# A change to a kernel

A Trainium2 kernel in raw Bass. Each change is traced through the code before it is run; then its result is given, and at the end why.

## The inputs

From the reference program:

~~~python
kernel_name = 'mk_early_fusion_embed_d1_tok_img512_r4_e080c5'
~~~

The reference program's inputs, by name, type and shape:

~~~text
x: float32 [16, 32, 32, 29]
x_txt: int32 [16, 77]
L0_tok_W: float32 [29, 128]
L0_txt_pos_table: float32 [512, 128]
L0_txt_nest_table: float32 [16, 128]
L0_txt_seg_table: float32 [8, 128]
L0_txt_W: float32 [384, 128]
L0_attn_kernel: float32 [24, 128, 64]
L0_attn_head_kernel: float32 [512, 128]
L0_ffn_ln_scale: float32 [128]
L0_ffn_ln_bias: float32 [128]
L0_ffn_shared_in_w: float32 [512, 128]
L0_ffn_shared_out_w: float32 [128, 256]
L0_ffn_shared_out_b: float32 [128]
L0_ffn_expert_in_w: float32 [512, 128]
L0_ffn_expert_out_weight: float32 [8, 128, 256]
L0_ffn_expert_out_bias: float32 [8, 128]
L0_ffn_group_gate_w: float32 [2, 128]
L0_ffn_expert_gate_w: float32 [8, 128]
L0_ffn_group_bias: float32 [2]
L0_ffn_expert_bias: float32 [8]
~~~

## The kernel

This version passes the check below. Parts that the changes do not touch are left out, as marked.

~~~python
from contextlib import ExitStack
import numpy as np
import concourse.bass as bass
from concourse import mybir
from concourse.alu_op_type import AluOpType as ALU
F32 = mybir.dt.float32
F32R = mybir.dt.float32r
I32 = mybir.dt.int32
ACT = mybir.ActivationFunctionType
AX = mybir.AxisListType
P = 128
B, HW, F = 16, 1024, 29
TXT = 77
T = HW + TXT
TP = T + 1
IMG = HW // P
NT = IMG + 1
TW = NT * P
D = 128
H, DH = 8, 64
PAIRS = H // 2
CHUNK = 368
CHUNKS = [(0, CHUNK), (CHUNK, CHUNK), (2 * CHUNK, TP - 2 * CHUNK)]
NC = len(CHUNKS)
STEPS = NC * NT
ALL = PAIRS * STEPS
GW = 3 * P
E, EG, HID = 8, 4, 256
KC = HID // P
HALF = H * DH // 2
EPS = 1e-5
NEST, SEG = 16, 8
LANES = 4
SB = 3
NP = 3
PROJ = [4 + j for j in range(NT)]
STATS, TURN, GATE, WEIGHTS = 13, 18, 22, 25
EMBED = 59
MAXROW = 23
STORE = 102
PAUSE = ("pause",)
DIV = 4
def rows(t):
    return P if t < IMG else TXT
def queries(j):
    return P if j < IMG else TP - IMG * P
LOAD = {"v": (48, 0, 36), "qk": (48, 95, 130), "max": (16, 50, 0), "maxrow": (10, 50, 0), "sum": (65, 0, 36),
        "proj": (88, 20, 0), "turn1": (30, 50, 50), "turn2": (30, 0, 50), "gate": (60, 180, 0),
        "count": (30, 0, 50), "up": (48, 60, 20), "upx": (48, 60, 36), "shared": (66, 20, 0),
        "expert": (135, 155, 0), "turnx": (20, 0, 40), "embed": (90, 70, 0)}
STEP = (130, 0, 70)
JOB = {"invert": 63, "scale": 45, "split": 50, "statistics": 90, "moments": 130, "rank": 200, "weights": 200}
EVEN_MAX, EVEN_V, EVEN_POST = (0, 1, 0), (1, 0, 0), (1, 0.5, 0)
def projections(p):
    return [("qk", p, "kq"[n % 2], n // 2) for n in range(2 * NC)]
def maxima(p):
    units, first_need, seen = [], {}, set()
    for n in range(1, 2 * NC):
        c0, cw = CHUNKS[(n - 1) // 2]
        new = [("max", p, i, j, c) for i in range(2) for j in range(NT) for c in range(n // 2 + 1)
               if j * P + queries(j) <= c0 + cw and (i, j, c) not in seen]
        seen |= {u[2:] for u in new}
        first_need[new[0]] = projections(p)[0 if n == 1 else n:n + 1]
        units += new
    return units, first_need
def load(u):
    return LOAD["upx" if u[0] == "up" and u[2:] == (1, u[3], 1) else u[0]]
def plan(attn, post, prep):
    at = [[] for _ in range(ALL)]
    used = [list(STEP) if attn else [0, 0, 0] for _ in range(ALL)]
    def job(s, name):
        used[s][1] += JOB[name]
    def put(s, u):
        at[s].append(u)
        used[s] = [a + b for a, b in zip(used[s], load(u))]
        if u[0] == "sum":
            for part in range(DIV):
                job(s + 1 + part, "invert")
            job(s + 1 + DIV, "scale")
        if load(u) == LOAD["upx"]:
            job(s + 2, "split")
    def fill(units, first, last, weights):
        def weighted(loads):
            return sum(w * x for w, x in zip(weights, loads))
        def place(level):
            s, backlog, places = first, 0, []
            for u in units:
                while s <= last and (u == PAUSE or weighted(used[s]) + backlog >= level):
                    backlog = max(0, backlog + weighted(used[s]) - level)
                    s += 1
                    if u == PAUSE:
                        break
                if s > last:
                    return None
                if u != PAUSE:
                    places.append((s, u))
                    backlog += weighted(load(u))
            return places
        level = 50
        while place(level) is None:
            level += 2
        for s, u in place(level):
            put(s, u)
# ... lines 104 to 118 left out
    if prep:
# ... lines 120 to 125 left out
        for g in range(3):
            put(EMBED + 11 + g, ("turn1", g))
    for p in range(PAIRS):
        if (attn and p < PAIRS - 1) or (prep and p == PAIRS - 1):
            nxt = (p + 1) % PAIRS
            for n, u in enumerate(projections(nxt)):
                put(STEPS * p + n, u)
            fill(maxima(nxt)[0], STEPS * p + 3, STEPS * p + MAXROW - 1, EVEN_MAX)
            put(STEPS * p + MAXROW, ("maxrow", nxt))
    if attn:
        fill([("v", 1, j) for j in range(NT)], MAXROW, 2 * STEPS - 3, EVEN_V)
    if prep:
        fill([("v", 0, j) for j in range(NT)], EMBED + 15, ALL - 2, EVEN_V)
    if post:
        units = []
        for c in range(3):
            for path in (1, 0):
                units += [("up", c, path, k, half) for k in range(KC) for half in range(2)] + [PAUSE]
            for t in range(3 * c, 3 * c + 3):
                units += [("shared", t), ("expert", t, 0), ("expert", t, 1)]
        fill(units, WEIGHTS + 3, STORE - 2, EVEN_POST)
    return at
class Segment:
    def __init__(self, attn, post, prep, before):
        self.attn, self.post, self.prep = attn, post, prep
        self.ends = post
        self.at = plan(attn, post, prep)
        self.before = before
        self.uses = [0] * LANES
        self.bank, self.order = {}, {}
        n = 0
        for units in self.at:
            for u in units:
                k = n % LANES
                self.bank[u] = k
                self.uses[k] += 1
                self.order[u] = self.uses[k]
                n += 1
    def after(self, times):
        return [b + times * u for b, u in zip(self.before, self.uses)]
    def value(self, it, u):
        k = self.bank[u]
        return it * self.uses[k] + self.before[k] + self.order[u]
def fusion_kernel(nc, x, x_txt, tok_w, pos, nest, seg, txt_w, attn_w, head_w, ln_scale, ln_bias,
                  sh_in, sh_out, sh_out_b, ex_in, ex_out, ex_out_b, group_w, expert_w,
                  group_b, expert_b, pe_table, out):
    ctx = ExitStack()
    text_dram = nc.dram_tensor("text_rows", (B, TXT, D), F32, kind="Internal").ap()
    resid_dram = nc.dram_tensor("resid_rows", (B, P, NT * D), F32, kind="Internal").ap()
    def sb(stack, name, shape, dt=F32):
        return stack.enter_context(nc.sbuf_tensor(name, shape, dt))
    def sem(name):
        return ctx.enter_context(nc.semaphore(name))
    scores = ctx.enter_context(nc.psum_tensor("scores", [P, SB, 512], F32))
    o_ps = ctx.enter_context(nc.psum_tensor("o_ps", [P, 512], F32))
    work = ctx.enter_context(nc.psum_tensor("work", [P, LANES, 512], F32))
    ident = sb(ctx, "ident", [P, P])
    ones = sb(ctx, "ones", [P, DH])
    wqk_hi = sb(ctx, "wqk_hi", [P, 2, H, DH], F32R)
    wqk_lo = sb(ctx, "wqk_lo", [P, 2, H, DH], F32R)
    wv_hi = sb(ctx, "wv_hi", [P, H * DH], F32R)
    wv_lo = sb(ctx, "wv_lo", [P, H * DH], F32R)
    wo = sb(ctx, "wo", [P, PAIRS, D])
    up_hi = sb(ctx, "up_hi", [P, 2, 4, P], F32R)
    up_lo = sb(ctx, "up_lo", [P, 2, 4, P], F32R)
# ... lines 191 to 207 left out
    s_chain = sem("s_chain")
    with ExitStack() as tmp:
# ... lines 210 to 235 left out
        N_ZEROED = 4
        @block.gpsimd
        def _(pool):
            nc.gpsimd.memset(ident[:], 0.0).then_inc(s_pool, 1)
            pool.wait_ge(s_pool, 1)
            nc.gpsimd.affine_select(out=ident[:], in_=ident[:], compare_op=ALU.not_equal, fill=1.0,
                                    base=0, pattern=[[-1, P]], channel_multiplier=1).then_inc(s_pool, 1)
            nc.gpsimd.iota(iota_e[:], pattern=[[1, NEST]], base=0, channel_multiplier=0,
                           allow_small_or_imprecise_dtypes=True).then_inc(s_pool, 1)
        @block.sync
        def _(sp):
            sp.dma_start(tok_i[:], x_txt).then_inc(loaded, 16)
            sp.dma_start(pos_raw[:], pos[0:TXT, :]).then_inc(raw_loaded, 16)
            sp.dma_start(tab_raw[0:NEST, :], nest).then_inc(raw_loaded, 16)
            sp.dma_start(tab_raw[NEST:NEST + SEG, :], seg).then_inc(raw_loaded, 16)
            sp.dma_start(txt_wr[:], txt_w.rearrange("(a p) n -> p a n", p=P)).then_inc(raw_loaded, 16)
            sp.dma_start(gates_raw[0:2, :], group_w).then_inc(raw_loaded, 16)
            sp.dma_start(gates_raw[2:2 + E, :], expert_w).then_inc(raw_loaded, 16)
            sp.dma_start(in_raw[:, 0], sh_in.rearrange("(a p) n -> p a n", p=P)).then_inc(raw_loaded, 16)
            sp.dma_start(in_raw[:, 1], ex_in.rearrange("(a p) n -> p a n", p=P)).then_inc(raw_loaded, 16)
            sp.dma_start(out_raw[:, 0], sh_out).then_inc(raw_loaded, 16)
            sp.dma_start(out_raw[:, 1:], ex_out.rearrange("e p n -> p e n")).then_inc(raw_loaded, 16)
            sp.dma_start(attn_raw[:], attn_w.rearrange("a p n -> p a n")).then_inc(raw_loaded, 16)
            sp.dma_start(wo[:], head_w.rearrange("(a p) n -> p a n", p=P)).then_inc(raw_loaded, 16)
            sp.dma_start(ln_cols[:, 0:1], ln_scale.rearrange("(p a) -> p a", a=1)).then_inc(raw_loaded, 16)
            sp.dma_start(ln_cols[:, 1:2], ln_bias.rearrange("(p a) -> p a", a=1)).then_inc(raw_loaded, 16)
            sp.dma_start(gate_b[:, 0:2], group_b.rearrange("(a n) -> a n", a=1).broadcast_to((P, 2))).then_inc(raw_loaded, 16)
            sp.dma_start(gate_b[:, 2:2 + E], expert_b.rearrange("(a n) -> a n", a=1).broadcast_to((P, E))).then_inc(raw_loaded, 16)
            sp.wait_ge(zeroed, N_ZEROED)
            for q in range(4):
                sp.dma_start(bias_rows[32 * q:32 * q + E, q, :], ex_out_b).then_inc(raw_loaded, 16)
                sp.dma_start(bias_rows[32 * q + E:32 * q + E + 1, q, :],
                             sh_out_b.rearrange("(a n) -> a n", a=1)).then_inc(raw_loaded, 16)
                sp.dma_start(tok_blocks[32 * q:32 * q + F, q, :], tok_w).then_inc(raw_loaded, 16)
            sp.wait_ge(s_taken, 11)
            sp.dma_start(text_dram.rearrange("b t d -> t b d"), text_h[:]).then_inc(s_stored, 16)
            sp.wait_ge(s_stored, 16)
            sp.wait_ge(raw_loaded, 16 * 28)
# ... lines 274 to 277 left out
        NG = len(groups)
        @block.tensor
        def _(pe):
            pe.wait_ge(raw_loaded, 16 * 28)
            pe.wait_ge(s_pool, 2)
            nc.tensor.transpose(work[:, 0, 0:2 + E], gates_raw[:], ident[0:2 + E, 0:2 + E])
            nc.tensor.transpose(work[:, 0, 16:16 + TXT], pos_raw[:], ident[0:TXT, 0:TXT])
            nc.tensor.transpose(work[:, 0, 128:128 + NEST + SEG], tab_raw[:],
                                ident[0:NEST + SEG, 0:NEST + SEG]).then_inc(s_turned, 1)
            pe.wait_ge(s_dve, 1)
            nc.tensor.transpose(work[0:TXT, 1, 0:B], idx[:, 0, :], ident[0:B, 0:B])
            nc.tensor.transpose(work[0:TXT, 1, B:2 * B], idx[:, 1, :], ident[0:B, 0:B]).then_inc(s_turned, 1)
            pe.wait_ge(s_taken, 1)
            nc.tensor.matmul(work[0:TXT, 2, 0:D], pos_t[:], txt_wr[:, 0, :], start=True, stop=True)
            nc.tensor.matmul(work[0:NEST + SEG, 2, D:2 * D], tabs_n[:], txt_wr[:, 1, :], start=True, stop=False)
            nc.tensor.matmul(work[0:NEST + SEG, 2, D:2 * D], tabs_s[:], txt_wr[:, 2, :],
                             start=False, stop=True).then_inc(s_turned, 1)
            pe.wait_ge(s_taken, 3)
            for g in range(4):
                for i in range(4):
                    last = nc.tensor.transpose(work[0:NEST + SEG, g, i * TXT:(i + 1) * TXT],
                                               onehot[:, 4 * g + i, :], ident[0:TXT, 0:TXT])
                last.then_inc(s_turned, 1)
            for g in range(4):
                pe.wait_ge(s_taken, 4 + g)
                for i in range(4):
                    last = nc.tensor.matmul(work[0:TXT, g, i * D:(i + 1) * D],
                                            hot_t[:, 4 * g + i, :], rows24[:], start=True, stop=True)
                last.then_inc(s_turned, 1)
            for g, group in enumerate(groups):
                pe.wait_ge(s_taken, 8 + g)
                for i, (src, _) in enumerate(group):
                    last = nc.tensor.transpose(work[:, g % LANES, i * P:(i + 1) * P], src, ident[:])
                last.then_inc(s_turned, 1)
        @block.scalar
        def _(act):
            act.wait_ge(raw_loaded, 16 * 28)
            v = attn_raw[:].rearrange("p (h w) n -> p w h n", w=3)
            nc.scalar.copy(wqk_hi[:, 0], v[:, 0])
            nc.scalar.copy(wqk_hi[:, 1], v[:, 1])
            nc.scalar.copy(wv_hi[:].rearrange("p (h n) -> p h n", h=H), v[:, 2]).then_inc(s_hi, 1)
            for g, group in enumerate(groups):
                act.wait_ge(s_turned, 12 + g)
                w = work[:, g % LANES, :]
                if g < 2:
                    nc.scalar.copy(up_hi[:, g].rearrange("p a n -> p (a n)"), w).then_inc(s_hi, 1)
                    continue
                for i in range(len(group)):
                    m = 4 * (g - 2) + i
                    e, k = m // KC, m % KC
                    dst = down_sh[:, k, :] if e == 0 else down_hi[:, k, (e - 1) * D:e * D]
                    ins = nc.scalar.copy(dst, w[:, i * P:(i + 1) * P])
                ins.then_inc(s_hi, 1)
        @block.vector
        def _(dve):
# ... lines 333 to 338 left out
            def then(ins):
                done[0] += 1
                ins.then_inc(chain, 1)
                dve.wait_ge(chain, done[0])
            dve.wait_ge(loaded, 16)
            dve.wait_ge(zeroed, N_ZEROED)
# ... lines 345 to 384 left out
            for g in range(4):
                dve.wait_ge(s_turned, 8 + g)
                nc.vector.tensor_tensor(text_h[:, 4 * g:4 * g + 4, :],
                                        work[0:TXT, g, :].rearrange("p (a b) -> p a b", a=4),
                                        base[:].unsqueeze(1).broadcast_to((TXT, 4, D)), ALU.add).then_inc(s_taken, 1)
            for g, group in enumerate(groups):
                dve.wait_ge(s_hi, 2 + g)
# ... lines 392 to 396 left out
                for i in range(len(group)):
                    m = 4 * (g - 2) + i
                    e, k = m // KC, m % KC
                    if e > 0:
                        cols = slice((e - 1) * D, e * D)
                        ins = nc.vector.tensor_tensor(down_lo[:, k, cols], w[:, i * P:(i + 1) * P],
                                                      down_hi[:, k, cols], ALU.subtract)
                ins.then_inc(s_taken, 1)
            v = attn_raw[:].rearrange("p (h w) n -> p w h n", w=3)
            nc.vector.tensor_tensor(wqk_lo[:, 0], v[:, 0], wqk_hi[:, 0], ALU.subtract)
            nc.vector.tensor_tensor(wqk_lo[:, 1], v[:, 1], wqk_hi[:, 1], ALU.subtract)
            nc.vector.tensor_tensor(wv_lo[:].rearrange("p (h n) -> p h n", h=H), v[:, 2],
                                    wv_hi[:].rearrange("p (h n) -> p h n", h=H), ALU.subtract)
    yt_hi = sb(ctx, "yt_hi", [P, TW], F32R)
    yt_lo = sb(ctx, "yt_lo", [P, TW], F32R)
    q_a = [[sb(ctx, f"q_a{r}{i}", [P, TP], F32R) for i in range(2)] for r in range(2)]
    k_a = [[sb(ctx, f"k_a{r}{i}", [P, TP], F32R) for i in range(2)] for r in range(2)]
    q_b = [[sb(ctx, f"q_b{r}{i}", [P, TP], F32R) for i in range(2)] for r in range(2)]
    k_b = [[sb(ctx, f"k_b{r}{i}", [P, TP], F32R) for i in range(2)] for r in range(2)]
    values = sb(ctx, "values", [P, NT, H * DH])
    probs = sb(ctx, "probs", [P, NP, 2, CHUNK])
    sums = sb(ctx, "sums", [P, 2, 2, CHUNK])
    heads_t = sb(ctx, "heads_t", [P, PAIRS, TW])
    part_max = sb(ctx, "part_max", [P, 2 * NT, NC])
    neg_max = sb(ctx, "neg_max", [P, 2 * NT])
    max_rows = sb(ctx, "max_rows", [2 * NT, P], F32R)
    h_in = sb(ctx, "h_in", [P, NT, D])
    h_out = sb(ctx, "h_out", [P, NT, D])
    normed = sb(ctx, "normed", [P, NT * D])
    x_t = normed[:, 0:2 * P]
    counts = sb(ctx, "counts", [P, 12, 32])
    counts_t = sb(ctx, "counts_t", [P, 3 * P])
    flat_hi = sb(ctx, "flat_hi", [P, GW], F32R)
    flat_lo = sb(ctx, "flat_lo", [P, GW], F32R)
    hid = sb(ctx, "hid", [P, 2, KC, GW])
    hid_hi = sb(ctx, "hid_hi", [P, KC, GW], F32R)
    hid_lo = sb(ctx, "hid_lo", [P, KC, GW], F32R)
    stats = sb(ctx, "stats", [P, NT, 6])
# ... lines 435 to 447 left out
    e_max = sb(ctx, "e_max", [P, NT])
    rank = sb(ctx, "rank", [P, NT, EG])
    beats = sb(ctx, "beats", [P, 3, NT, 3])
    four = sb(ctx, "four", [P, EG])
    den = sb(ctx, "den", [P, 2, NT])
    comb = sb(ctx, "comb", [P, NT, E])
    filled = [sem(f"work_filled{k}") for k in range(LANES)]
    drained = [sem(f"work_drained{k}") for k in range(LANES)]
    x_loaded = sem("x_loaded")
    seeded = sem("seeded")
    resid_stored = sem("resid_stored")
    resid_loaded = sem("resid_loaded")
    out_stored = sem("out_stored")
    max_loaded = sem("max_loaded")
    scores_ready = sem("scores_ready")
    probs_ready = sem("probs_ready")
    probs_used = sem("probs_used")
    sums_done = sem("sums_done")
    heads_out = sem("heads_out")
    heads_scaled = sem("heads_scaled")
    qk_hi = sem("qk_hi")
    max_ready = sem("max_ready")
    yt_hi_ready = sem("yt_hi_ready")
    var_ready = [sem(f"var_ready{n}") for n in range(2)]
    rstd_ready = [sem(f"rstd_ready{n}") for n in range(2)]
    shift_ready = [sem(f"shift_ready{n}") for n in range(2)]
    norm_ready = [sem(f"norm_ready{n}") for n in range(2)]
    flat_split = sem("flat_split")
    sel_ready = sem("sel_ready")
    sel_exp = sem("sel_exp")
    counted = sem("counted")
    tanh_ready = sem("tanh_ready")
    hid_hi_ready = sem("hid_hi_ready")
    hid_split = sem("hid_split")
    sp_passed = sem("sp_passed")
    cleared = sem("cleared")
    prepared = sem("prepared")
    PREPARED = 2
    last_max = [maxima(p)[0][-1] for p in range(PAIRS)]
    max_needs = {}
    for p in range(PAIRS):
        max_needs.update(maxima(p)[1])
    pro = Segment(False, False, True, [0] * LANES)
# ... lines 491 to 494 left out
    def wait(eng, s, v):
        if not isinstance(v, int) or v > 0:
            eng.wait_ge(s, v)
    def wait_filled(eng, seg, it, u):
        wait(eng, filled[seg.bank[u]], seg.value(it, u))
    def wait_drained(eng, seg, it, *units):
        for k in range(LANES):
            of_bank = [u for u in units if seg.bank[u] == k]
            if of_bank:
                wait(eng, drained[k], seg.value(it, max(of_bank, key=seg.order.get)))
    def wait_bank(eng, seg, it, u, *needed):
        wait(eng, drained[seg.bank[u]], seg.value(it, u) - 1)
        wait_drained(eng, seg, it, *[n for n in needed if seg.bank[n] != seg.bank[u]])
    def run(eng, step):
        def iteration(seg, it, b):
            for s in range(ALL):
                step(seg, it, b, s)
        iteration(pro, 0, -1)
        iteration(first, 0, 0)
        with eng.Fori(1, B - 1) as b:
            iteration(loop, b - 1, b)
        iteration(last, 0, B - 1)
        iteration(epi, 0, B)
    def cut(s):
        return s // STEPS, s % STEPS // NT, s % NT
    def summed(s):
        return (NT - 1) * (s // NT) + max(s % NT, 1)
    block = ctx.enter_context(nc.Block())
    @block.tensor
    def _(pe):
        def needs(u):
            if u in (("v", 0, 0), ("qk", 0, "k", 0)):
                return [("turn1", g) for g in range(3)]
            if u[0] == "max":
                return max_needs.get(u, [])
            if u[0] == "gate":
                return [("turn2", g) for g in range(3)]
            if u[0] == "shared":
                return [("up", u[1] // 3, 0, k, 1) for k in range(KC)] + [("count",)]
            if u[0] == "embed":
                return [("turnx",)]
            return []
        def unit(seg, it, b, u):
            k, kind = seg.bank[u], u[0]
# ... lines 539 to 559 left out
            elif kind == "maxrow":
                pe.wait_ge(max_ready, PAIRS * b + (u[1] - 1) % PAIRS + 2)
                mm = nc.tensor.transpose(w[0:2 * NT, 0:P], neg_max[:], ident[:])
            elif kind == "sum":
                q = u[1]
                bb = b - 1 if q == PAIRS * NC - 1 else b
                pe.wait_ge(sums_done, (NT - 1) * (PAIRS * NC * bb + q + 1))
                cw = CHUNKS[q % NC][1]
                for i in range(2):
                    mm = nc.tensor.matmul(w[64 * i:64 * i + 64, 0:cw], ones[:], sums[:, q % 2, i, 0:cw],
                                          start=True, stop=True)
            elif kind == "proj":
                j = u[1]
                if j == 0:
                    pe.wait_ge(heads_scaled, PAIRS * NC * b - 1)
                if (j + 1) * P > CHUNKS[-1][0] and j * P <= CHUNKS[-1][0]:
                    pe.wait_ge(heads_scaled, PAIRS * NC * b)
                for p in range(PAIRS):
                    mm = nc.tensor.matmul(w[:, 0:D], heads_t[:, p, j * P:(j + 1) * P], wo[:, p, :],
# ... lines 579 to 630 left out
        def score(seg, b, s):
            p, c, t = cut(s)
            if s % STEPS == 0:
                pe.wait_ge(max_loaded, 64 * (PAIRS * b + p + 1))
            c0, cw = CHUNKS[c]
            n = rows(t)
# ... lines 637 to 644 left out
        def weigh(seg, it, b, s):
# ... lines 646 to 652 left out
            if t == 0:
                wait(pe, heads_out, PAIRS * NC * b + s // NT)
            cw, n = CHUNKS[c][1], rows(t)
            for i in range(2):
# ... lines 657 to 660 left out
        def step(seg, it, b, s):
            units = seg.at[s]
            if seg.attn:
                score(seg, b, s)
            if s == 0 and seg.ends:
                weigh(seg, it, b - 1, ALL - 1)
            if seg.attn and s > 0:
                early = len(units) // 2 if s % NT else 0
                for u in units[:early]:
                    unit(seg, it, b, u)
                units = units[early:]
                weigh(seg, it, b, s - 1)
            for u in units:
                unit(seg, it, b, u)
# ... lines 675 to 677 left out
    def _(act):
        def unit(seg, it, b, u):
            k, kind = seg.bank[u], u[0]
            w = work[:, k, :]
            if kind not in ("v", "qk", "sum", "turn1", "turn2", "count", "up", "turnx") or (kind == "up" and u[4]):
                return
            wait_filled(act, seg, it, u)
            if kind == "v":
                _, half, j = u
                wait(act, probs_used, ALL * b if half else ALL * b + ALL // 2)
                nc.scalar.copy(values[:, j, half * HALF:(half + 1) * HALF], w[:, 0:HALF]).then_inc(drained[k], 1)
            elif kind == "qk":
                _, p, what, c = u
                c0, cw = CHUNKS[c]
                for i in range(2):
                    src = w[64 * i:64 * i + 64, 0:cw]
                    a, z = (k_a, k_a) if what == "k" else (q_a, q_b)
                    nc.scalar.copy(a[p % 2][i][0:64, c0:c0 + cw], src)
                    o = 64 if what == "k" else 0
                    nc.scalar.copy(z[p % 2][i][o:o + 64, c0:c0 + cw], src).then_inc(qk_hi, 1)
            elif kind == "sum":
                q = u[1]
                cw = CHUNKS[q % NC][1]
                nc.scalar.copy(sums[:, q % 2, 0, 0:cw], w[:, 0:cw]).then_inc(drained[k], 1)
            elif kind == "turn1":
                g = u[1]
                nc.scalar.copy(yt_hi[:, g * GW:(g + 1) * GW], w[:, 0:GW]).then_inc(yt_hi_ready, 1)
            elif kind == "turn2":
                g = u[1]
                nc.scalar.activation(normed[:, g * GW:(g + 1) * GW], w[:, 0:GW], ACT.Identity,
                                     bias=ln_cols[:, 1:2], scale=ln_cols[:, 0:1]).then_inc(drained[k], 1)
            elif kind == "count":
                nc.scalar.copy(counts_t[:], w[:, 0:3 * P]).then_inc(drained[k], 1)
            elif kind == "turnx":
                nc.scalar.copy(x_t, w[:, 0:2 * P]).then_inc(drained[k], 1)
            elif kind == "up":
                _, c, path, k2, half = u
                nc.scalar.activation(hid[:, path, k2, :], w[:, 0:GW], ACT.Tanh, scale=0.5).then_inc(tanh_ready, 1)
        def normalise(n, item, src, g):
            act.wait_ge(shift_ready[n], item + 1)
            for j in range(3 * g, 3 * g + 3):
                nc.scalar.activation(normed[:, j * D:(j + 1) * D], src[:, j, :], ACT.Identity,
                                     bias=shift[n][:, j:j + 1], scale=rstd[n][:, j:j + 1]).then_inc(norm_ready[n], 1)
        def heads(seg, it, b, q):
            act.wait_ge(probs_used, ALL * b + NT * (q + 1))
            if q < NC and seg.post:
                wait_filled(act, seg, it, ("proj", 3 * q + 2))
            c0, cw = CHUNKS[q % NC]
            nc.scalar.copy(heads_t[:, q // NC, c0:c0 + cw], o_ps[:, 0:cw]).then_inc(heads_out, 1)
        def step(seg, it, b, s):
            if seg.attn:
                p, c, t = cut(s)
                wait(act, probs_used, ALL * b + s - NP + 1)
                if not isinstance(b, int) or b > 0 or s >= NP:
                    wait(act, sums_done, (NT - 1) * PAIRS * NC * b + summed(s - NP))
                cw, n = CHUNKS[c][1], rows(t)
                for i in range(2):
                    h = 2 * s + i
                    act.wait_ge(scores_ready, 2 * ALL * b + h + 1)
                    nc.scalar.activation(probs[0:n, s % NP, i, 0:cw], scores[0:n, h % SB, 0:cw], ACT.Exp,
                                         scale=DH ** -0.5).then_inc(probs_ready, 1)
                if t == 0 and s > 0:
                    heads(seg, it, b, s // NT - 1)
            if s == 0 and seg.ends:
                heads(seg, it, b - 1, PAIRS * NC - 1)
            if seg.post and s == GATE + 2:
                act.wait_ge(sel_ready, b)
                nc.scalar.activation(e_exp[:], e_sel[:], ACT.Exp).then_inc(sel_exp, 1)
            for u in seg.at[s]:
                unit(seg, it, b, u)
            if seg.post and TURN - 2 <= s <= TURN:
                normalise(1, b - 1, h_out, s - TURN + 2)
            if seg.prep and EMBED + 8 <= s <= EMBED + 10:
                normalise(0, b + 1, h_in, s - EMBED - 8)
            for u in seg.at[s - 1] if s > 0 else []:
                if load(u) == LOAD["upx"]:
                    wait_drained(act, seg, it, u)
                    nc.scalar.copy(hid_hi[:, u[3], :], hid[:, 1, u[3], :]).then_inc(hid_hi_ready, 1)
        act.wait_ge(prepared, PREPARED)
        run(act, step)
    @block.vector
    def _(dve):
        done = [0]
        inverted = {}
        def then(ins):
            done[0] += 1
            ins.then_inc(s_chain, 1)
            dve.wait_ge(s_chain, done[0])
        def unit(seg, it, b, u):
            k, kind = seg.bank[u], u[0]
            w = work[:, k, :]
            if kind in ("v", "sum", "turn2", "count", "turnx"):
                return
            wait_filled(dve, seg, it, u)
            if kind == "qk":
                _, p, what, c = u
                c0, cw = CHUNKS[c]
                n = 12 * (PAIRS * b + (p - 1) % PAIRS + 1) + 4 * c + 2 * "kq".index(what)
                for i in range(2):
                    dve.wait_ge(qk_hi, n + i + 1)
                    src = w[64 * i:64 * i + 64, 0:cw]
                    if what == "k":
                        ins = nc.vector.tensor_tensor(k_b[p % 2][i][0:64, c0:c0 + cw], src,
                                                      k_a[p % 2][i][0:64, c0:c0 + cw], ALU.subtract)
                    else:
                        ins = nc.vector.tensor_tensor(q_a[p % 2][i][64:128, c0:c0 + cw], src,
# ... lines 784 to 794 left out
            elif kind == "maxrow":
                wait(dve, max_loaded, 64 * (PAIRS * b + (u[1] - 1) % PAIRS + 1))
                nc.vector.tensor_copy(max_rows[:], w[0:2 * NT, 0:P]).then_inc(drained[k], 1)
            elif kind == "proj":
# ... lines 799 to 801 left out
            elif kind == "turn1":
                g = u[1]
                dve.wait_ge(yt_hi_ready, 3 * (b + 1) + g + 1)
                cols = slice(g * GW, (g + 1) * GW)
                nc.vector.tensor_tensor(yt_lo[:, cols], w[:, 0:GW], yt_hi[:, cols], ALU.subtract).then_inc(drained[k], 1)
            elif kind == "gate":
                nc.vector.tensor_tensor(logits[:], w[:, 0:NT * (2 + E)].rearrange("p (a n) -> p a n", a=NT),
# ... lines 809 to 812 left out
            elif kind == "up":
                _, c, path, k2, half = u
                o = hid[:, path, k2, :]
                if half == 0:
                    dve.wait_ge(tanh_ready, 12 * (b - 1) + 4 * c + 2 * (1 - path) + k2 + 1)
                    nc.vector.scalar_tensor_tensor(out=o, in0=o, scalar=1.0, in1=w[:, 0:GW], op0=ALU.add,
                                                   op1=ALU.mult).then_inc(drained[k], 1)
                else:
                    wait_drained(dve, seg, it, ("up", c, path, k2, 0))
                    nc.vector.scalar_tensor_tensor(out=o, in0=o, scalar=0.5, in1=w[:, 0:GW], op0=ALU.mult,
                                                   op1=ALU.mult).then_inc(drained[k], 1)
                if u[2:] == (0, 1, 1) and c < 2:
                    split_flat(seg, it, c + 1)
            elif kind == "shared":
                t = u[1]
                nc.vector.tensor_tensor(h_out[:, t, :], w[:, 0:D], h_out[:, t, :], ALU.add).then_inc(drained[k], 1)
            elif kind == "expert":
                _, t, g = u
                wait_drained(dve, seg, it, ("expert", t, 0) if g else ("shared", t))
                o = h_out[:, t, :]
                for e in range(EG):
                    ins = nc.vector.scalar_tensor_tensor(
                        out=o, in0=w[:, e * D:(e + 1) * D], scalar=comb[:, t, g * EG + e:g * EG + e + 1],
                        in1=o, op0=ALU.mult, op1=ALU.add)
                    if e < EG - 1:
                        then(ins)
                ins.then_inc(drained[k], 1)
            elif kind == "embed":
                g = u[1]
                wait(dve, seeded, 32 * (b + 2))
                o = h_in[:, 4 * g:4 * g + 4, :].rearrange("p a n -> p (a n)")
                nc.vector.tensor_tensor(o, w, o, ALU.add).then_inc(drained[k], 1)
        def divide(seg, it, b, q, part):
            n = PAIRS * NC * (b - 1 if q == PAIRS * NC - 1 else b) + q
            c0, cw = CHUNKS[q % NC]
            inverse = sums[:, q % 2, 0, :]
            if part == 0:
                wait_drained(dve, seg, it, ("sum", q))
            if part < DIV:
                cols = slice(part * CHUNK // DIV, min((part + 1) * CHUNK // DIV, cw))
                done[0] += 1
                nc.vector.reciprocal(inverse[:, cols], inverse[:, cols]).then_inc(s_chain, 1)
                inverted[q] = done[0]
            else:
                dve.wait_ge(s_chain, inverted[q])
                dve.wait_ge(heads_out, n + 1)
                o = heads_t[:, q // NC, c0:c0 + cw]
                nc.vector.tensor_tensor(o, inverse[:, 0:cw], o, ALU.mult).then_inc(heads_scaled, 1)
        def split_flat(seg, it, c):
            wait_drained(dve, seg, it, ("turn2", c))
            src = normed[:, c * GW:(c + 1) * GW]
            then(nc.vector.tensor_copy(flat_hi[:], src))
            nc.vector.tensor_tensor(flat_lo[:], src, flat_hi[:], ALU.subtract).then_inc(flat_split, 1)
        def statistics(src, tiles):
            for j in tiles:
                ins = nc.vector.bn_stats(stats[:, j, :], src[:, j, :])
            return ins
        def moments(n):
            nc.vector.tensor_tensor(mean2[:], stats[:, :, 1], stats[:, :, 4], ALU.add)
            nc.vector.tensor_tensor(msq[:], stats[:, :, 2], stats[:, :, 5], ALU.add)
            then(nc.vector.tensor_tensor(mdiff[:], stats[:, :, 1], stats[:, :, 4], ALU.subtract))
            nc.vector.tensor_scalar(neg_mean[n][:], mean2[:], -0.5, None, ALU.mult)
            then(nc.vector.scalar_tensor_tensor(out=mdiff[:], in0=mdiff[:], scalar=0.25, in1=mdiff[:],
                                                op0=ALU.mult, op1=ALU.mult))
            ins = nc.vector.scalar_tensor_tensor(out=var[n][:], in0=msq[:], scalar=1.0 / D, in1=mdiff[:],
                                                 op0=ALU.mult, op1=ALU.add)
            then(ins)
            scale, eps = (1.0 + EPS, EPS * EPS) if n else (1.0, EPS)
            nc.vector.tensor_scalar(var[n][:], var[n][:], scale, eps, ALU.mult, ALU.add).then_inc(var_ready[n], 1)
        def choose_group():
            nc.vector.tensor_tensor(g_on[:, 0, :], logits[:, :, 0], logits[:, :, 1], ALU.is_ge)
            then(nc.vector.tensor_tensor(g_on[:, 1, :], logits[:, :, 1], logits[:, :, 0], ALU.is_gt))
            for g, o in ((0, e_tmp), (1, e_sel)):
                ins = nc.vector.tensor_tensor(o[:], logits[:, :, 2 + g * EG:2 + (g + 1) * EG],
                                              g_on[:, g, :].unsqueeze(2).broadcast_to((P, NT, EG)), ALU.mult)
            then(ins)
            then(nc.vector.tensor_tensor(e_sel[:], e_sel[:], e_tmp[:], ALU.add))
            then(nc.vector.tensor_reduce(e_max[:], e_sel[:], AX.X, ALU.max))
        def rank_experts():
            for d in (1, 2, 3):
                nc.vector.tensor_tensor(beats[:, d - 1, :, 0:EG - d], e_sel[:, :, d:], e_sel[:, :, 0:EG - d], ALU.is_gt)
            then(nc.vector.tensor_copy(rank[:], four[:].unsqueeze(1).broadcast_to((P, NT, EG))))
            nc.vector.tensor_tensor(e_sel[:], e_sel[:], e_max[:].unsqueeze(2).broadcast_to((P, NT, EG)),
                                    ALU.subtract).then_inc(sel_ready, 1)
            for d in (1, 2, 3):
                m = beats[:, d - 1, :, 0:EG - d]
                then(nc.vector.tensor_tensor(rank[:, :, 0:EG - d], rank[:, :, 0:EG - d], m, ALU.add))
                then(nc.vector.tensor_tensor(rank[:, :, d:], rank[:, :, d:], m, ALU.subtract))
            then(nc.vector.tensor_scalar(rank[:], rank[:], 1.5, None, ALU.is_lt))
        def weights(b):
            for g in range(2):
                nc.vector.tensor_tensor(counts[:, 0:NT, g * EG:(g + 1) * EG], rank[:],
# ... lines 905 to 910 left out
            then(nc.vector.scalar_tensor_tensor(out=den[:, 0, :], in0=den[:, 0, :], scalar=1e-8, in1=den[:, 1, :],
                                                op0=ALU.mult, op1=ALU.add))
            then(nc.vector.reciprocal(den[:, 1, :], den[:, 0, :]))
            then(nc.vector.tensor_tensor(e_tmp[:], e_tmp[:], den[:, 1, :].unsqueeze(2).broadcast_to((P, NT, EG)),
                                         ALU.mult))
            for g in range(2):
                ins = nc.vector.tensor_tensor(comb[:, :, g * EG:(g + 1) * EG], e_tmp[:],
                                              g_on[:, g, :].unsqueeze(2).broadcast_to((P, NT, EG)), ALU.mult)
            then(ins)
        def step(seg, it, b, s):
            if s == 0:
                if done[0]:
                    nc.vector.sem_clear(s_chain)
                done[0] = 0
            for u in seg.at[s - 2] if s > 1 else []:
                if load(u) == LOAD["upx"]:
                    _, c, _, k2, _ = u
                    dve.wait_ge(hid_hi_ready, 3 * KC * (b - 1) + KC * c + k2 + 1)
                    nc.vector.tensor_tensor(hid_lo[:, k2, :], hid[:, 1, k2, :], hid_hi[:, k2, :],
                                            ALU.subtract).then_inc(hid_split, 1)
            for u in seg.at[s]:
                unit(seg, it, b, u)
            for part in range(DIV + 1):
                for u in seg.at[s - 1 - part] if s > part else []:
                    if u[0] == "sum":
                        divide(seg, it, b, u[1], part)
            if seg.post:
                for g in range(3):
                    if s == PROJ[3 * g + 2] + 1:
                        wait_drained(dve, seg, it, *[("proj", j) for j in range(3 * g, 3 * g + 3)])
                        then(statistics(h_out, range(3 * g, 3 * g + 3)))
                if s == STATS:
                    moments(1)
                if s == TURN + 3:
                    split_flat(seg, it, 0)
                if s == GATE + 1:
                    rank_experts()
                if s == WEIGHTS:
                    weights(b)
            if seg.prep:
                for g in range(2):
                    if s == EMBED + 2 + g:
                        wait_drained(dve, seg, it, ("embed", g))
                        then(statistics(h_in, range(4 * g, 4 * g + 4 + g)))
                if s == EMBED + 4:
                    moments(0)
# ... lines 957 to 959 left out
        for r in range(2):
            for i in range(2):
                then(nc.vector.memset(k_b[r][i][64:128, :].bitcast(F32), 0.0))
                nc.vector.memset(k_b[r][i][64:65, :].bitcast(F32), 1.0)
        nc.vector.memset(heads_t[:, :, TP:], 0.0)
        nc.vector.memset(part_max[:], 0.0)
        nc.vector.memset(minus_half[:], -0.5)
        nc.vector.memset(four[:, 0:1], 0.0)
        nc.vector.memset(four[:, 1:2], 1.0)
        nc.vector.memset(four[:, 2:3], 2.0)
        nc.vector.memset(four[:, 3:4], 3.0).then_inc(prepared, 1)
        dve.wait_ge(prepared, PREPARED)
        run(dve, step)
    @block.gpsimd
    def _(pool):
        def root(n, item):
            pool.wait_ge(var_ready[n], item + 1)
            nc.gpsimd.tensor_tensor(rstd[n][:], var[n][:], minus_half[:], ALU.pow).then_inc(rstd_ready[n], 1)
            pool.wait_ge(rstd_ready[n], item + 1)
            nc.gpsimd.tensor_tensor(shift[n][:], neg_mean[n][:], rstd[n][:], ALU.mult).then_inc(shift_ready[n], 1)
        def step(seg, it, b, s):
            if seg.post and s == STATS:
                root(1, b - 1)
            if seg.prep and s == EMBED + 4:
                root(0, b + 1)
            if not seg.attn:
                return
            p, c, t = cut(s)
            if t == 0:
                return
            q = s // NT
            cw, n = CHUNKS[c][1], rows(t)
            pool.wait_ge(probs_ready, 2 * (ALL * b + s + 1))
            acc = sums[0:n, q % 2, :, 0:cw]
            if t == 1:
                if not isinstance(b, int) or b > 0 or q >= 2:
                    pool.wait_ge(heads_scaled, PAIRS * NC * b + q - 1)
                nc.gpsimd.tensor_tensor(acc, probs[:, (s - 1) % NP, :, 0:cw], probs[:, s % NP, :, 0:cw],
                                        ALU.add).then_inc(sums_done, 1)
            else:
                pool.wait_ge(sums_done, (NT - 1) * (PAIRS * NC * b + q) + t - 1)
                nc.gpsimd.tensor_tensor(acc, acc, probs[0:n, s % NP, :, 0:cw], ALU.add).then_inc(sums_done, 1)
        for r in range(2):
            for i in range(2):
                ins = nc.gpsimd.memset(q_b[r][i][64:128, :].bitcast(F32), 0.0)
        ins.then_inc(prepared, 1)
        pool.wait_ge(prepared, PREPARED)
        run(pool, step)
    @block.sync
    def _(sp):
        def wait_then(sem_wait, *args):
            sem_wait(*args)
            sp.sem_inc(sp_passed, 1)
        x_rows = x.rearrange("b h w f -> b (h w) f").rearrange("b (p j) f -> b p j f", j=IMG)
        out_img = out[:, 0:HW, :].rearrange("b (p j) d -> b p j d", j=IMG)
        def seed(n):
            sp.dma_start(h_in[:, 0:IMG, :], pe_table.rearrange("(p j) d -> p j d", j=IMG)).then_inc(seeded, 16)
            sp.dma_start(h_in[0:TXT, IMG, :], text_dram[n]).then_inc(seeded, 16)
        def step(seg, it, b, s):
            if seg.post and s == 0:
                wait_then(sp.wait_ge, resid_stored, 16 * b)
                sp.dma_start(h_out[:].rearrange("p a n -> p (a n)"), resid_dram[b - 1]).then_inc(resid_loaded, 16)
            if seg.prep and s == 30:
                if seg.post:
                    wait_then(wait_drained, sp, seg, it, ("count",))
                sp.dma_start(counts[:, 0:IMG, 0:F], x_rows[b + 1]).then_inc(x_loaded, 16)
                wait_then(wait, sp, norm_ready[0], NT * (b + 1))
                seed(b + 1)
            if seg.prep and s == EMBED + 3:
                wait_then(wait_drained, sp, seg, it, ("embed", 1))
                sp.dma_start(resid_dram[b + 1], h_in[:].rearrange("p a n -> p (a n)")).then_inc(resid_stored, 16)
                wait_then(sp.wait_ge, resid_stored, 16 * (b + 2))
            for u in seg.at[s]:
                if u[0] == "maxrow":
                    wait_then(wait_drained, sp, seg, it, u)
                    for i in range(2):
                        row = q_b[u[1] % 2][i][64:65, :].bitcast(F32)
                        r = i * NT
                        sp.dma_start(row[:, 0:HW].rearrange("p (a n) -> p a n", a=IMG),
                                     max_rows[r:r + IMG, :].bitcast(F32)).then_inc(max_loaded, 16)
                        sp.dma_start(row[:, HW:TP], max_rows[r + IMG:r + NT, 0:TP - HW].bitcast(F32)).then_inc(max_loaded, 16)
            if seg.post and s == STORE:
                wait_then(wait_drained, sp, seg, it, ("expert", NT - 1, 1))
                sp.dma_start(out_img[b - 1], h_out[:, 0:IMG, :]).then_inc(out_stored, 16)
                sp.dma_start(out[b - 1, HW:T, :], h_out[0:TXT, IMG, :]).then_inc(out_stored, 16)
                wait_then(sp.wait_ge, out_stored, 32 * b)
        wait_then(sp.wait_ge, cleared, 1)
        run(sp, step)
    ctx.close()
_INS = ['x', 'x_txt', 'L0_tok_W', 'L0_txt_pos_table', 'L0_txt_nest_table', 'L0_txt_seg_table', 'L0_txt_W',
        'L0_attn_kernel', 'L0_attn_head_kernel', 'L0_ffn_ln_scale', 'L0_ffn_ln_bias', 'L0_ffn_shared_in_w',
        'L0_ffn_shared_out_w', 'L0_ffn_shared_out_b', 'L0_ffn_expert_in_w', 'L0_ffn_expert_out_weight',
        'L0_ffn_expert_out_bias', 'L0_ffn_group_gate_w', 'L0_ffn_expert_gate_w', 'L0_ffn_group_bias',
        'L0_ffn_expert_bias']
def position_table():
    position = np.arange(HW, dtype=np.float32)[:, None]
    div_term = np.exp(np.arange(0, D, 2, dtype=np.float32) * np.float32(-np.log(10000.0) / D))
    table = np.zeros((HW, D), dtype=np.float32)
    table[:, 0::2] = np.sin(position * div_term)
    table[:, 1::2] = np.cos(position * div_term)
    return table
def kernel(**inputs):
    import concourse.bacc as bacc
# ... lines 1063 to 1065 left out
    for name in _INS + ["pe_table"]:
        a = np.ascontiguousarray(inputs[name] if name in inputs else position_table())
        arrays[f"in_{name}_dram"] = a
        args.append(nc.dram_tensor(f"in_{name}_dram", a.shape, mybir.dt.from_np(a.dtype), kind="ExternalInput").ap())
    args.append(nc.dram_tensor("out_0_dram", (B, T, D), F32, kind="ExternalOutput").ap())
# ... lines 1071 to 1074 left out
~~~

## The check

Each version is built for the chip and then run in the instruction-level simulator with its race detector on. The run must end, and the outputs must be finite and agree with the reference within bounds. A version can fail by a data race, a semaphore race, a deadlock, NaN or inf, wrong values, a read of memory that it has not written, or a refusal by the build. The simulator fills memory that was never written with NaN and refuses most reads of bytes that still belong to an earlier tile.

## Change 1, to the kernel above

~~~diff
--- before.py
+++ after.py
@@ -39,7 +39,8 @@
 MAXROW = 23
 STORE = 102
 PAUSE = ("pause",)
-DIV = 4
+INVERT, SCALE_LAST = 2, 6
+RW = 8
 def rows(t):
     return P if t < IMG else TXT
 def queries(j):
@@ -49,7 +50,7 @@
         "count": (30, 0, 50), "up": (48, 60, 20), "upx": (48, 60, 36), "shared": (66, 20, 0),
         "expert": (135, 155, 0), "turnx": (20, 0, 40), "embed": (90, 70, 0)}
 STEP = (130, 0, 70)
-JOB = {"invert": 63, "scale": 45, "split": 50, "statistics": 90, "moments": 130, "rank": 200, "weights": 200}
+JOB = {"invert": 8, "split": 50, "statistics": 90, "moments": 130, "rank": 200, "weights": 200}
 EVEN_MAX, EVEN_V, EVEN_POST = (0, 1, 0), (1, 0, 0), (1, 0.5, 0)
 def projections(p):
     return [("qk", p, "kq"[n % 2], n // 2) for n in range(2 * NC)]
@@ -74,9 +75,7 @@
         at[s].append(u)
         used[s] = [a + b for a, b in zip(used[s], load(u))]
         if u[0] == "sum":
-            for part in range(DIV):
-                job(s + 1 + part, "invert")
-            job(s + 1 + DIV, "scale")
+            job(s + INVERT, "invert")
         if load(u) == LOAD["upx"]:
             job(s + 2, "split")
     def fill(units, first, last, weights):
@@ -144,7 +143,12 @@
             for t in range(3 * c, 3 * c + 3):
                 units += [("shared", t), ("expert", t, 0), ("expert", t, 1)]
         fill(units, WEIGHTS + 3, STORE - 2, EVEN_POST)
-    return at
+    return [beside_weighing(units) for units in at]
+def beside_weighing(units):
+    sums = [u for u in units if u[0] == "sum"]
+    others = [u for u in units if u[0] != "sum"]
+    n = len(units) // 2
+    return others[:n] + sums + others[n:]
 class Segment:
     def __init__(self, attn, post, prep, before):
         self.attn, self.post, self.prep = attn, post, prep
@@ -171,6 +175,7 @@
                   group_b, expert_b, pe_table, out):
     ctx = ExitStack()
     text_dram = nc.dram_tensor("text_rows", (B, TXT, D), F32, kind="Internal").ap()
+    inv_dram = nc.dram_tensor("inverse_rows", (2, 2 * CHUNK), F32, kind="Internal").ap()
     resid_dram = nc.dram_tensor("resid_rows", (B, P, NT * D), F32, kind="Internal").ap()
     def sb(stack, name, shape, dt=F32):
         return stack.enter_context(nc.sbuf_tensor(name, shape, dt))
@@ -416,6 +421,7 @@
     values = sb(ctx, "values", [P, NT, H * DH])
     probs = sb(ctx, "probs", [P, NP, 2, CHUNK])
     sums = sb(ctx, "sums", [P, 2, 2, CHUNK])
+    inv_cols = sb(ctx, "inv_cols", [2 * CHUNK // RW, RW])
     heads_t = sb(ctx, "heads_t", [P, PAIRS, TW])
     part_max = sb(ctx, "part_max", [P, 2 * NT, NC])
     neg_max = sb(ctx, "neg_max", [P, 2 * NT])
@@ -465,6 +471,10 @@
     sums_done = sem("sums_done")
     heads_out = sem("heads_out")
     heads_scaled = sem("heads_scaled")
+    cols_loaded = sem("cols_loaded")
+    cols_inverted = sem("cols_inverted")
+    cols_stored = sem("cols_stored")
+    inverse_loaded = [sem(f"inverse_loaded{r}") for r in range(2)]
     qk_hi = sem("qk_hi")
     max_ready = sem("max_ready")
     yt_hi_ready = sem("yt_hi_ready")
@@ -515,6 +525,8 @@
             iteration(loop, b - 1, b)
         iteration(last, 0, B - 1)
         iteration(epi, 0, B)
+    def item_of(b, q):
+        return PAIRS * NC * (b - 1 if q == PAIRS * NC - 1 else b) + q
     def cut(s):
         return s // STEPS, s % STEPS // NT, s % NT
     def summed(s):
@@ -758,7 +770,6 @@
     @block.vector
     def _(dve):
         done = [0]
-        inverted = {}
         def then(ins):
             done[0] += 1
             ins.then_inc(s_chain, 1)
@@ -842,22 +853,9 @@
                 wait(dve, seeded, 32 * (b + 2))
                 o = h_in[:, 4 * g:4 * g + 4, :].rearrange("p a n -> p (a n)")
                 nc.vector.tensor_tensor(o, w, o, ALU.add).then_inc(drained[k], 1)
-        def divide(seg, it, b, q, part):
-            n = PAIRS * NC * (b - 1 if q == PAIRS * NC - 1 else b) + q
-            c0, cw = CHUNKS[q % NC]
-            inverse = sums[:, q % 2, 0, :]
-            if part == 0:
-                wait_drained(dve, seg, it, ("sum", q))
-            if part < DIV:
-                cols = slice(part * CHUNK // DIV, min((part + 1) * CHUNK // DIV, cw))
-                done[0] += 1
-                nc.vector.reciprocal(inverse[:, cols], inverse[:, cols]).then_inc(s_chain, 1)
-                inverted[q] = done[0]
-            else:
-                dve.wait_ge(s_chain, inverted[q])
-                dve.wait_ge(heads_out, n + 1)
-                o = heads_t[:, q // NC, c0:c0 + cw]
-                nc.vector.tensor_tensor(o, inverse[:, 0:cw], o, ALU.mult).then_inc(heads_scaled, 1)
+        def invert(b, q):
+            dve.wait_ge(cols_loaded, 32 * (item_of(b, q) + 1))
+            nc.vector.reciprocal(inv_cols[:], inv_cols[:]).then_inc(cols_inverted, 1)
         def split_flat(seg, it, c):
             wait_drained(dve, seg, it, ("turn2", c))
             src = normed[:, c * GW:(c + 1) * GW]
@@ -930,10 +928,9 @@
                                             ALU.subtract).then_inc(hid_split, 1)
             for u in seg.at[s]:
                 unit(seg, it, b, u)
-            for part in range(DIV + 1):
-                for u in seg.at[s - 1 - part] if s > part else []:
-                    if u[0] == "sum":
-                        divide(seg, it, b, u[1], part)
+            for u in seg.at[s - INVERT] if s >= INVERT else []:
+                if u[0] == "sum":
+                    invert(b, u[1])
             if seg.post:
                 for g in range(3):
                     if s == PROJ[3 * g + 2] + 1:
@@ -977,17 +974,29 @@
             nc.gpsimd.tensor_tensor(rstd[n][:], var[n][:], minus_half[:], ALU.pow).then_inc(rstd_ready[n], 1)
             pool.wait_ge(rstd_ready[n], item + 1)
             nc.gpsimd.tensor_tensor(shift[n][:], neg_mean[n][:], rstd[n][:], ALU.mult).then_inc(shift_ready[n], 1)
+        def scale(b, q):
+            c0, cw = CHUNKS[q % NC]
+            o = heads_t[:, q // NC, c0:c0 + cw]
+            pool.wait_ge(inverse_loaded[q % 2], 32 * (PAIRS * NC // 2 * b + q // 2 + 1))
+            pool.wait_ge(heads_out, PAIRS * NC * b + q + 1)
+            nc.gpsimd.tensor_tensor(o, sums[:, q % 2, 0, 0:cw], o, ALU.mult).then_inc(heads_scaled, 1)
         def step(seg, it, b, s):
             if seg.post and s == STATS:
                 root(1, b - 1)
             if seg.prep and s == EMBED + 4:
                 root(0, b + 1)
+            if seg.post and s == 0:
+                scale(b - 1, PAIRS * NC - 2)
+            if seg.post and s == SCALE_LAST:
+                scale(b - 1, PAIRS * NC - 1)
             if not seg.attn:
                 return
             p, c, t = cut(s)
+            q = s // NT
+            if t == 0 and q > 1:
+                scale(b, q - 2)
             if t == 0:
                 return
-            q = s // NT
             cw, n = CHUNKS[c][1], rows(t)
             pool.wait_ge(probs_ready, 2 * (ALL * b + s + 1))
             acc = sums[0:n, q % 2, :, 0:cw]
@@ -1038,6 +1047,21 @@
                         sp.dma_start(row[:, 0:HW].rearrange("p (a n) -> p a n", a=IMG),
                                      max_rows[r:r + IMG, :].bitcast(F32)).then_inc(max_loaded, 16)
                         sp.dma_start(row[:, HW:TP], max_rows[r + IMG:r + NT, 0:TP - HW].bitcast(F32)).then_inc(max_loaded, 16)
+                elif u[0] == "sum":
+                    wait_then(wait_drained, sp, seg, it, u)
+                    for i in range(2):
+                        row = sums[64 * i:64 * i + 1, u[1] % 2, 0, :]
+                        half = slice(i * CHUNK // RW, (i + 1) * CHUNK // RW)
+                        sp.dma_start(inv_cols[half, :], row.rearrange("p (a n) -> p a n", n=RW)).then_inc(cols_loaded, 16)
+            for u in seg.at[s - INVERT] if s >= INVERT else []:
+                if u[0] == "sum":
+                    n = item_of(b, u[1])
+                    wait_then(sp.wait_ge, cols_inverted, n + 1)
+                    sp.dma_start(inv_dram[u[1] % 2].rearrange("(a n) -> a n", n=RW), inv_cols[:]).then_inc(cols_stored, 16)
+                    wait_then(sp.wait_ge, cols_stored, 16 * (n + 1))
+                    for i in range(2):
+                        row = inv_dram[u[1] % 2:u[1] % 2 + 1, i * CHUNK:(i + 1) * CHUNK]
+                        sp.dma_start(sums[64 * i:64 * i + 64, u[1] % 2, 0, :], row.broadcast_to((DH, CHUNK))).then_inc(inverse_loaded[u[1] % 2], 16)
             if seg.post and s == STORE:
                 wait_then(wait_drained, sp, seg, it, ("expert", NT - 1, 1))
                 sp.dma_start(out_img[b - 1], h_out[:, 0:IMG, :]).then_inc(out_stored, 16)
~~~

### Trace

1. The diff, in order.
- Constants: `DIV` goes; `INVERT, SCALE_LAST = 2, 6` and `RW = 8` arrive. `JOB` loses "scale" and "invert" becomes 8.
- `plan`: one job at `s + INVERT`; `beside_weighing` moves sum units to the middle of a step.
- New `inv_dram` (2, 736) and `inv_cols` [92, 8]. New semaphores `cols_loaded`, `cols_inverted`, `cols_stored`, `inverse_loaded[2]`; helper `item_of`.
- VectorE: `divide` goes; `invert` works on `inv_cols`.
- GpSimd: `scale` multiplies `heads_t` by `sums[:, q % 2, 0]` and raises `heads_scaled`.
- SP: loads, store and broadcast loads around `invert`.

2. Shapes. 368 / 8 = 46, so the halves are partitions 0:46 and 46:92 of `inv_cols`. The source `row.rearrange("p (a n) -> p a n", n=RW)` is [1, 46, 8] against [46, 8]; the maxrow DMA already pairs [1, 8, 128] with [8, 128]. The later source dims stay inside one partition, as the SBUF page demands. The store sees [92, 8], and flat index a*8+n is i*368+col, exactly what `i * CHUNK:(i + 1) * CHUNK` reads back. The broadcast is [1, 368] to (64, 368). `inv_cols` costs 32 bytes per partition. Shapes agree.

3. Does the full-width row read unwritten bytes? `CHUNKS` widths are 368, 368, 366. For q=2 ScalarE writes only `0:cw` = 0:366 of slot 0, yet the DMA reads 368. Columns 366:368 of slot 0 hold the q=0 inverse, written full width by its broadcast. q=5 and q=11 use slot 1 after q=3/q=1 and q=9/q=7, full width likewise; q=8 follows q=6. The first users of the slots, q=0 and q=1, have width 368. The stale two columns are finite and nonzero, and `scale` reads only `0:cw`. No NaN.

4. Chain for one item n. SP waits the sum unit's drain (ScalarE's copy), then issues two loads, +32 on `cols_loaded`. VectorE waits `32 * (item_of(b, q) + 1)`, so both loads have landed, inverts in place, and raises `cols_inverted`. SP waits n+1, stores, waits `cols_stored` 16*(n+1), then broadcasts. The DRAM read thus follows a full completion count, which the Trainium skill's DMA page requires since queue order alone is no order. The broadcast overwrites `sums` only after both loads finished reading it. The `inv_cols` reload of n+1 is issued after SP's wait on `cols_stored`, so it cannot overtake the store.

5. Semaphore values. `item_of` gives 12b+q for q=0..10 and 12(b-1)+11 for q=11 in the next iteration: consecutive. For `inverse_loaded`, q=0, b=0 waits 32; q=10, b=0 waits 192; q=0, b=1 waits 32*(6+1)=224. q=11 called with b-1 gives 32*(6(b-1)+6). Can increments of a later item meet an earlier wait? Item q+2 of one parity is summed only after GpSimd ran `scale` of q, so its broadcasts follow that wait. Item q+1 has the other semaphore. For `cols_loaded`, the next loads follow SP's wait on `cols_inverted`, raised after VectorE's wait. No ambiguous wait.

6. Slot reuse. At t==1 GpSimd waits `heads_scaled` 12b+q-1. For q=2 that is 12b+1, reached by `scale(b, 0)` at t==0 of the same q. For q=0 it is 12b-1, reached by `scale(b - 1, 10)` at step 0; for q=1 (step 10) it is 12b, reached by step 6. The wait also covers the GpSimd-to-GpSimd core hazard. `inv_dram` slot reuse follows through the same chain: `scale` wait, accumulation, PE sum, ScalarE copy, drain, SP.

7. Readers of `heads_t`. `scale` waits `heads_out` 12b+q+1 before reading ScalarE's copy. PE's proj 0 waits 12b-1, and proj 5 (columns 640:768, touching 736) waits 12b. Item 11 writes columns 736 on, untouched by proj 0..4. All increments of `heads_scaled` now come from one engine, in item order. ScalarE's rewrite of a chunk for q<3 waits on the proj that read it. GpSimd's operands are both SBUF, so the PSUM prohibition is met.

8. Does GpSimd at step 6 starve the chain it waits for? The sum placement is in lines 104 to 118, partly left out. The old code bounds it: VectorE's unit proj 5 at step 9 precedes `divide` in that step and needs item 11 scaled, so the old scale at s+5 had to lie at step 8 or before, hence s ≤ 3, provided the placement is unchanged. Then inversion is at step 5 or before. ScalarE at step 8 needs only `sums_done` through step 5, so nothing before step 9 needs GpSimd past step 6. Step 0's `scale` needs item 10, inverted in the previous iteration. For q≥2 `scale` sits at 9q, well after accumulation of q-2 finished at 9(q-1)-1. Epilogue: both post scales precede `if not seg.attn: return`.

9. SP blocking VectorE. Step 62 waits for embed 1, whose statistics VectorE itself awaits at 62; step 30 waits for count, which depends on VectorE only through step 25's weights; step 102 waits for the last expert, placed by 100. These wait on work at or before their own steps. VectorE's wait at s+2 needs SP at s, and SP at s+2 needs VectorE at s+2 after its load. No cycle appears in the printed lines.

10. Reordering. `plan` returns the new order before `Segment` assigns banks, and PE, ScalarE and VectorE all iterate `seg.at`, so bank counts stay consistent. With n = len//2, `early` covers `others[:n]` and the sum follows weighing; other units keep their relative order. Could the lighter VectorE load pull maxima ahead of their projections? Groups hold 4, 4, 12, 10, 24 units; the first 8 need projections up to step 2 and filling starts at 3. Unit 9 needs step 3, unit 21 step 4, unit 31 step 5; at 50 each, a level near 200 to 250 cannot put 20 units into step 3. Closed. `PAUSE` still puts experts two steps past their `upx`.

11. Removed waits. VectorE no longer touches `sums` or `heads_t` in the loop, so its drain and `heads_out` waits go with those accesses. All printed remaining `s_chain` increments pass through `then`, which waits, so `sem_clear` is safe.

12. No fault stands. The riskiest new access is the broadcast write into `sums`, closed before reuse by `pool.wait_ge(inverse_loaded[q % 2], ...)` and before its start by `cols_stored`. The residual risk is the unseen sum placement. The forecast is a pass.

Verdict before the run: it passes the check (chance of passing: 83 in 100).

### Result

The version passed the check. It also gave the right result on a Trainium2 chip.

## Why change 1 passed

A near version failed with a semaphore race:

~~~text
SemaphoreRace: SP (I-17725) increments semaphore 133:inverse_loaded from 6016 to 6032 and is not ordered after Pool (I-17016)'s wait for it >= 6016, which can be met by SP (I-17708) (incremented it to 6000), SP (I-17709) (incremented it to 6016) and also by SP (I-17709) (incremented it to 6016) and this update: on hardware the wait may pass after either.
~~~

From that version to this one:

~~~diff
--- before.py
+++ after.py
@@ -475,5 +475,5 @@
     cols_inverted = sem("cols_inverted")
     cols_stored = sem("cols_stored")
-    inverse_loaded = sem("inverse_loaded")
+    inverse_loaded = [sem(f"inverse_loaded{r}") for r in range(2)]
     qk_hi = sem("qk_hi")
     max_ready = sem("max_ready")
@@ -978,5 +978,5 @@
             c0, cw = CHUNKS[q % NC]
             o = heads_t[:, q // NC, c0:c0 + cw]
-            pool.wait_ge(inverse_loaded, 32 * (PAIRS * NC * b + q + 1))
+            pool.wait_ge(inverse_loaded[q % 2], 32 * (PAIRS * NC // 2 * b + q // 2 + 1))
             pool.wait_ge(heads_out, PAIRS * NC * b + q + 1)
             nc.gpsimd.tensor_tensor(o, sums[:, q % 2, 0, 0:cw], o, ALU.mult).then_inc(heads_scaled, 1)
@@ -1062,5 +1062,5 @@
                     for i in range(2):
                         row = inv_dram[u[1] % 2:u[1] % 2 + 1, i * CHUNK:(i + 1) * CHUNK]
-                        sp.dma_start(sums[64 * i:64 * i + 64, u[1] % 2, 0, :], row.broadcast_to((DH, CHUNK))).then_inc(inverse_loaded, 16)
+                        sp.dma_start(sums[64 * i:64 * i + 64, u[1] % 2, 0, :], row.broadcast_to((DH, CHUNK))).then_inc(inverse_loaded[u[1] % 2], 16)
             if seg.post and s == STORE:
                 wait_then(wait_drained, sp, seg, it, ("expert", NT - 1, 1))
~~~

The easiest place to break is the count on which `scale` waits. In the near version one `inverse_loaded` served every item. The message's wait for 6016 is 32*188, which fits b=15, q=7. I-17708 and I-17709 are then likely item 7's two broadcasts, and the update from 6016 to 6032 is likely item 8's first.

Item 8 fills slot 0, and the latest `scale` that its accumulation waits for, through `heads_scaled`, is that of item 6. `scale(b, 7)` runs at t==0 of q=9, so SP may broadcast item 8 before that wait is passed. The message names the fault: the increment is not ordered after a wait that it can also help meet, and SP does not wait for the increments that the wait counts before it issues item 8's broadcasts. The skill's DMA page agrees: with two DMAs on one semaphore, the later one's early engine completions can fill the count.

The passing line waits on `inverse_loaded[q % 2]`, for item 7 at 32*(90+3+1)=3008. The next increment there belongs to item 9. Its sum follows GpSimd's q=9 accumulation, which comes after `scale(b, 7)` and, at t==1, a wait on `heads_scaled` through item 7. Then `sums_done`, the PE matmul, ScalarE's copy and SP's drain wait lead to the broadcast. The near version on a chip: not run.

The trace in hindsight. The forecast was right. Step 5 decided it: items of one parity are separated by `scale`, and "Item q+1 has the other semaphore", which is the exact difference from the near version. The recount agrees: waits 32, 192 and 224, maxima groups of 4, 4, 12, 10 and 24, and old sum placement at s ≤ 3. Step 8 rested on the left-out sum placement, bounded by the old code; step 4's spacing of loads rests on it too. Step 10's "a level near 200 to 250" was an estimate, not computed. The pass settles for this run that the placement neither deadlocks nor reorders the chain.

To carry over. When a change alternates DMA-filled slots and counts their loads, check for each wait that the next increment of the same semaphore is ordered after it or after the increments that it counts; if the next item's load is ordered after neither, a semaphore per slot keeps the counts apart.
